# A change to a kernel

A Trainium2 kernel in raw Bass. Each change is traced through the code before it is run; then its result is given, and at the end why.

## The inputs

From the reference program:

~~~python
kernel_name = 'mk_early_fusion_d1_tok_img1024_r4_230333'
~~~

The reference program's inputs, by name, type and shape:

~~~text
x: float32 [64, 3, 96, 96]
txt: float32 [64, 32, 256]
L0_tok_W_lin: float32 [256, 768]
L0_tok_b_lin: float32 [256]
L0_tok_class_token: float32 [1, 1, 256]
L0_tok_position_embeddings: float32 [1, 37, 256]
L0_attn_W_dq: float32 [256, 64]
L0_attn_W_uq: float32 [64, 256]
L0_attn_q_ln_g: float32 [64]
L0_attn_q_ln_b: float32 [64]
L0_attn_W_dkv: float32 [256, 64]
L0_attn_W_ukv: float32 [64, 512]
L0_attn_kv_ln_g: float32 [64]
L0_attn_kv_ln_b: float32 [64]
L0_attn_W_o: float32 [256, 256]
L0_ffn_w12: float32 [8, 1024, 256]
L0_ffn_w3: float32 [8, 256, 512]
L0_ffn_gate_w: float32 [8, 256]
~~~

## The kernel

This version passes the check below. Parts that the changes do not touch are left out, as marked.

~~~python
import concourse.bass as bass
from concourse import mybir
from contextlib import ExitStack
P = 128
BATCH, IMG, TXT = 64, 36, 32
S = 1 + IMG + TXT
TOKENS = BATCH * S
HEAD_ROWS = 5
BODY = 32
SPLIT = P // HEAD_ROWS
BODY_TILES = BATCH * BODY // P
HEAD_TILES = -(-BATCH // SPLIT)
TOKEN_TILES = 2 * BODY_TILES + HEAD_TILES
PADDED = TOKEN_TILES * P
D = 256
F = 768
FK = F // P
DK = D // P
EMBEDDED = BODY_TILES + HEAD_TILES
HEADS, DH = 16, 16
PAIR = 2 * S
PAIRS = HEADS // 2
ROWS = 8
SLOTS = -(-S // ROWS)
KEYS = [3 * ROWS, 6 * ROWS, S]
# ... lines 26 to 31 stand in the diff
E = 8
# ... lines 33 to 38 stand in the diff
ROW = D + E
EPS = 1e-5
UNROLL = 8
MASKED = -1e30
def build(nc, patches, txt, w_lin, pos_tiled, offset_tiled, w_down, gamma, beta, w_uq, w_uk, w_uv, w_o, w_o_rows, w12, w3, out):
    fp32 = mybir.dt.float32
    i32 = mybir.dt.int32
    ALU = mybir.AluOpType
    ACT = mybir.ActivationFunctionType
    AX = mybir.AxisListType
    normed_rows = nc.dram_tensor("normed_rows", [PADDED, D], fp32, kind="Internal").ap()
    prob_rows = nc.dram_tensor("prob_rows", [PADDED, E], fp32, kind="Internal").ap()
    ctx = ExitStack()
    with ctx:
        def sem(name):
            return ctx.enter_context(nc.semaphore(name))
        def sb(stack, name, shape, dt=fp32):
            return stack.enter_context(nc.sbuf_tensor(name, shape, dt))
        def ps(stack, name, shape, dt=fp32):
            return stack.enter_context(nc.psum_tensor(name, shape, dt))
        W3 = sb(ctx, "W3", [P, E * HK * D])
        W12 = [sb(ctx, "W12_0", [P, E * 2 * HID])]
        scores_all = sb(ctx, "scores_all", [P, TOKEN_TILES, E])
        ident = sb(ctx, "ident", [P, P])
        consts_ready = sem("consts_ready")
        pads_cleared = sem("pads_cleared")
        before = sb(ctx, "before", [P, P])
# ... lines 66 to 73 left out
        store = sb(ctx, "store", [P, 4 * ROW + 3 * D])
# ... lines 75 to 78 left out
        until_gate(nc, sb, ps, sem, locals())
        route_and_experts(nc, ctx, sb, ps, sem, locals())
def until_gate(nc, sb, ps, sem, env):
    with ExitStack() as ctx:
        absorbed = sb(ctx, "absorbed", [P, PAIRS // 2, P])
        w_v = sb(ctx, "w_v", [P, P])
        w_o_sb = sb(ctx, "w_o_sb", [P, DK, ROW])
        minus_half = sb(ctx, "minus_half", [P, 2])
        zero_rows = sb(ctx, "zero_rows", [P, D])
        c_t = sb(ctx, "c_t", [P, TOKENS + ROWS])
        rows = sb(ctx, "rows", [P, TOKEN_TILES, ROW])
        c_swap = sb(ctx, "c_swap", [P, 4, SPAN])
# ... lines 91 to 97 stand in the diff
        output(nc, sb, ps, sem, env)
def after(eng, semaphore, value):
    if not (isinstance(value, int) and value <= 0):
        eng.wait_ge(semaphore, value)
def run_steps(eng, body, head, end, total, cycle=2):
    def peeled(n, count):
        body(n, n % cycle, lambda k: 0 <= n - k < count)
# ... lines 105 to 107 left out
    with eng.Fori(0, (end - head) // UNROLL) as i:
        for j in range(UNROLL):
            body(i * UNROLL + (head + j), (head + j) % cycle, lambda k: True)
# ... lines 111 to 117 left out
def tokens_of(t):
    if t < BODY_TILES:
        return t * (P // BODY), P // BODY, HEAD_ROWS, BODY
    if t < 2 * BODY_TILES:
        return (t - BODY_TILES) * (P // BODY), P // BODY, 1 + IMG, TXT
    b = (t - 2 * BODY_TILES) * SPLIT
    return b, min(SPLIT, BATCH - b), 0, HEAD_ROWS
# ... lines 125 to 127 left out
def load_swapped(sp, env, c):
    c_swap, c_t, keys_in = env["c_swap"], env["c_t"], env["keys_in"]
    for k in range(2):
        sp.dma_start(c_swap[k * PROJ:(k + 1) * PROJ, c % 4, :],
                     c_t[(1 - k) * PROJ:(2 - k) * PROJ, c * CHUNK * S:c * CHUNK * S + SPAN]).then_inc(keys_in[c % 4], 16)
# ... lines 133 to 140 stand in the diff
    for i, t in enumerate(WITH_PATCH):
        if i < BODY_TILES:
            ORDER.append(BODY_TILES + i)
        ORDER.append(t)
    PATCH_NO = {t: i for i, t in enumerate(WITH_PATCH)}
    N = len(ORDER)
    LOADS = 8
    PARTS = [1, 3, 4, 4, 4]
    PART_OF = [q for q, many in enumerate(PARTS) for _ in range(many)]
    with ExitStack() as ctx:
        patch_sb = [env["W12"][0][:, n * FK * P:(n + 1) * FK * P].rearrange("p (k t) -> p k t", k=FK) for n in range(LOADS)]
# ... lines 152 to 154 left out
        at = (FK + 4) * D
# ... lines 156 to 211 left out
        def _(sp):
            sp.dma_start(w_lin_sb[:, :, :], env["w_lin"].rearrange("(k p) d -> p k d", p=P)).then_inc(w_lin_in, 16)
            for m in range(EMBEDDED):
                if m >= LOADS:
                    sp.wait_ge(emb_mm, m - LOADS + 1)
                sp.dma_start(patch_sb[m % LOADS][:, :, :].rearrange("p k t -> p (k t)"),
                             patches[:, m * FK * P:(m + 1) * FK * P]).then_inc(patch_in[m % LOADS], 16)
                if m == 0:
                    sp.dma_start(base_sb[:, :, :], env["pos_tiled"].rearrange("(f p) d -> p f d", p=P)).then_inc(base_in, 16)
                    sp.dma_start(offset_sb[:, :, :], env["offset_tiled"].rearrange("(f p) d -> p f d", p=P)).then_inc(base_in, 16)
# ... lines 222 to 227 left out
            sp.dma_start(w_o_sb[:, :, 0:D], env["w_o"].rearrange("(k p) d -> p k d", p=P)).then_inc(later_in, 16)
            needed = [HEADS_AT, *range(5), *range(BODY_TILES, BODY_TILES + 5)]
            sp.wait_ge(c_t_cleared, 1)
            sp.wait_ge(ct_copied, max(ORDER.index(t) for t in needed) + 1)
            for c in range(4):
                load_swapped(sp, env, c)
            sp.wait_ge(later_in, 16 * 3)
        @block.gpsimd
        def _(pool):
            pool.memset(ident[:, :], 0.0).then_inc(consts_ready, 1)
            pool.memset(minus_half[:, :], -0.5).then_inc(consts_ready, 1)
            pool.memset(center[:, 1, :], -1.0 / D).then_inc(consts_ready, 1)
            pool.wait_ge(consts_ready, 3)
            pool.affine_select(out=ident[:, :], in_=ident[:, :], compare_op=ALU.not_equal, fill=1.0, base=0,
                               pattern=[[-1, P]], channel_multiplier=1).then_inc(consts_ready, 1)
            pool.memset(zero_rows[:, :], 0.0).then_inc(consts_ready, 1)
# ... lines 244 to 252 stand in the diff
                if active(2):
                    n = s - 2
                    pool.wait_ge(spread_z_done, n + 1)
                    after(pool, cn_ready, n - 1)
                    pool.tensor_tensor(rstd[n % 2][:, :], spread_z[n % 2][:, :], minus_half[:, :],
                                       ALU.pow).then_inc(rstd_done, 1)
                    pool.tensor_copy(rows[:, ORDER[n], D:ROW], z_sb[n % 3][:, P:WIDE]).then_inc(logits_kept, 1)
            steps(body)
        @block.scalar
        def _(act):
# ... lines 263 to 273 left out
            def body(s, active):
                if s == 3:
                    act.wait_ge(absorbed_done, 1)
                    act.activation(absorbed[:, :, :].rearrange("p h d -> p (h d)"), ps_absorbed[:, :],
                                   ACT.Copy).then_inc(absorbed_copied, 1)
                    act.wait_ge(gated_done, 1)
                    act.activation(w_o_sb[:, :, D:ROW], ps_gated, ACT.Copy).then_inc(gated_copied, 1)
                    act.wait_ge(affine_in, 32)
                if active(0):
                    act.wait_ge(xt_done, s + 1)
                    after(act, z_done, s - 1)
                    act.activation(x_t[s % 2][:, :, :], ps_xt[s % 2], ACT.Copy).then_inc(xt_copied, 1)
                if active(5):
                    n = s - 5
                    b, many, first, length = tokens_of(ORDER[n])
                    act.wait_ge(ct_done, n + 1)
                    by_batch = c_t[:, 0:TOKENS].rearrange("p (b s) -> p b s", s=S)
                    act.activation(by_batch[:, b:b + many, first:first + length],
                                   ps_ct[n % 2][:, 0:many * length].rearrange("p (b s) -> p b s", b=many),
                                   ACT.Identity, bias=beta_sb[:, 0:1], scale=gamma_sb[:, 0:1]).then_inc(ct_copied, 1)
                if active(1):
                    n = s - 1
                    act.wait_ge(z_copied, n + 1)
                    after(act, spread_z_done, n - 1)
                    for g in range(2):
                        act.activation(squares[n % 2][:, g, :], z_sb[n % 3][:, g * PROJ:(g + 1) * PROJ], ACT.Square,
                                       accum_out=sum_sq[n % 2][:, g:g + 1]).then_inc(squared, 1)
# ... lines 301 to 356 left out
        def _(pe):
# ... lines 358 to 365 left out
            def body(s, active):
# ... lines 367 to 372 left out
                if active(1):
# ... lines 374 to 378 left out
                    for k in range(DK):
                        mm = pe.matmul(ps_z[n % 2], x_t[n % 2][:, k, :], w_c[:, k, :], start=(k == 0), stop=(k == DK - 1))
                    mm.then_inc(z_done, 1)
                if active(5):
# ... lines 383 to 389 left out
                    pe.transpose(ps_ct[n % 2], cn[n % 3][:, :, :].rearrange("p g c -> p (g c)"),
                                 ident[:, :]).then_inc(ct_done, 1)
                if s == 2:
                    pe.wait_ge(heads_in, 32)
                    for h in range(HEADS):
                        pair, o = h // 2, h % 2
                        part = slice(pair // 2 % 2 * PROJ, (pair // 2 % 2 + 1) * PROJ)
                        at = (pair // 4 * 2 + pair % 2) * P + o * PROJ
                        mm = pe.matmul(ps_absorbed[part, at:at + PROJ], wq_heads[:, h, :], wk_heads[:, h, :],
                                       start=True, stop=True)
                    mm.then_inc(absorbed_done, 1)
                    pe.wait_ge(w_o_in, 16)
                    for k in range(DK):
                        for j in range(DK):
                            mm = pe.matmul(ps_gated[:, k, :], w_o_rows_sb[:, j, k * P:(k + 1) * P], w_c[:, j, P:WIDE],
                                           start=(j == 0), stop=(j == DK - 1))
                    mm.then_inc(gated_done, 1)
                if with_patch(s + 2):
# ... lines 408 to 411 left out
                    after(pe, emb_added, m - 1)
                    for k in range(FK):
                        mm = pe.matmul(ps_emb[m % 2], patch_sb[m % LOADS][:, k, :], w_lin_sb[:, k, :],
                                       start=(k == 0), stop=(k == FK - 1))
                    mm.then_inc(emb_mm, 1)
# ... lines 417 to 442 stand in the diff
        zero_marked, masked_done, max_done, shifted, exp_done = (
            sem("zero_marked"), sem("masked_done"), sem("max_done"), sem("shifted"), sem("exp_done"))
# ... lines 445 to 621 stand in the diff
            dve.tensor_scalar(lane_i[:, 1:2], lane_i[:, 0:1], 3, None, ALU.arith_shift_right).then_inc(lanes_made, 1)
            dve.tensor_copy(lane[:, 0:1], lane_i[:, 0:1]).then_inc(lanes_made, 1)
            dve.wait_ge(lanes_made, 2)
            dve.tensor_copy(lane[:, 1:2], lane_i[:, 1:2]).then_inc(lanes_made, 1)
            dve.wait_ge(lanes_made, 3)
            dve.scalar_tensor_tensor(lane[:, 2:3], lane[:, 1:2], -float(ROWS), lane[:, 0:1], ALU.mult,
                                     ALU.add).then_inc(lanes_made, 1)
# ... lines 629 to 668 stand in the diff
    out, rows, scores_all, minus_half, w_o_sb, o_t = (
        env[n] for n in ("out", "rows", "scores_all", "minus_half", "w_o_sb", "o_t"))
    with ExitStack() as ctx:
        iota_i = sb(ctx, "iota_i", [P, 2 * P + E + TILES + TOKEN_TILES], env["i32"])
        h_out, xn2, h_stored, xn2_stored = (env[n] for n in ("h_out", "xn2", "h_stored", "xn2_stored"))
# ... lines 674 to 678 left out
        ps_wo = [ps(ctx, f"ps_wo{n}", [P, 512])[:, 0:ROW] for n in range(4)]
# ... lines 680 to 689 left out
        def _(sp):
            for t in range(N):
                sp.wait_ge(h_out_ready, t + 1)
                sp.dma_start(out[t * P:(t + 1) * P, :], h_out[t % 4][:, 0:D]).then_inc(h_stored[t % 4], 16)
                if t >= 2:
                    sp.wait_ge(xn2_ready, t - 1)
                    sp.dma_start(normed_rows[(t - 2) * P:(t - 1) * P, :], xn2[(t - 2) % 3][:, :]).then_inc(xn2_stored[(t - 2) % 3], 16)
            for t in range(N - 2, N):
                sp.wait_ge(xn2_ready, t + 1)
                sp.dma_start(normed_rows[t * P:(t + 1) * P, :], xn2[t % 3][:, :]).then_inc(xn2_stored[t % 3], 16)
        @block.gpsimd
        def _(pool):
# ... lines 702 to 705 left out
            at = 0
# ... lines 707 to 727 left out
            def body(s, active):
                if active(3):
                    t = s - 3
                    act.wait_ge(shift2_done, t + 1)
                    after(act, xn2_stored[t % 3], 16 * (t // 3))
                    act.activation(scores_all[:, t, :], h_out[t % 4][:, D:ROW], ACT.Copy,
                                   scale=rstd2[t % 3][:, 0:1]).then_inc(gate_copied, 1)
                    act.activation(xn2[t % 3][:, :], h_out[t % 4][:, 0:D], ACT.Identity, bias=shift2[t % 2][:, 0:1],
                                   scale=rstd2[t % 3][:, 0:1]).then_inc(xn2_ready, 1)
# ... lines 737 to 747 left out
            def body(s, active):
                if active(0):
                    dve.wait_ge(wo_done, s + 1)
                    after(dve, h_stored[s % 4], 16 * (s // 4))
                    after(dve, xn2_ready, s - 3)
                    n = real_rows(s)
                    dve.tensor_tensor(h_out[s % 4][0:n, :], ps_wo[s % 4][0:n, :], rows[0:n, s, :],
                                      ALU.add).then_inc(h_out_ready, 1)
                if active(1):
                    t = s - 1
                    dve.wait_ge(stats2_done, t + 1)
                    after(dve, shift2_done, t - 2)
                    dve.bn_aggr(mv2[t % 3][:, :], stats2[t % 2][:, :]).then_inc(mv2_done, 1)
                if active(2):
                    t = s - 2
                    dve.wait_ge(rstd2_done, t + 1)
                    after(dve, xn2_ready, t - 1)
                    dve.scalar_tensor_tensor(shift2[t % 2][:, :], mv2[t % 3][:, 0:1], -1.0, rstd2[t % 3][:, :], ALU.mult,
                                             ALU.mult).then_inc(shift2_done, 1)
                if active(0):
                    dve.wait_ge(h_out_ready, s + 1)
                    dve.bn_stats(stats2[s % 2][:, :], h_out[s % 4][:, 0:D]).then_inc(stats2_done, 1)
                if active(1):
                    t = s - 1
                    dve.wait_ge(mv2_done, t + 1)
                    after(dve, rstd2_done, t - 1)
                    dve.tensor_scalar(spread2[t % 2][:, :], mv2[t % 3][:, 1:2], EPS, None, ALU.add).then_inc(spread2_done, 1)
            steps(body)
def route_and_experts(nc, outer, sb, ps, sem, env):
    fp32, i32, ALU, ACT, AX = env["fp32"], env["i32"], env["ALU"], env["ACT"], env["AX"]
    out, normed_rows, prob_rows, scores_all, ident = (
        env[n] for n in ("out", "normed_rows", "prob_rows", "scores_all", "ident"))
    tie_rank, before, real, ones, tile_no, token_f, place, trash_row, made = (
        env[n] for n in ("tie_rank", "before", "real", "ones", "tile_no", "token_f", "place", "trash_row", "made"))
    NT = TOKEN_TILES
    BUNCH = 7
    ctx = ExitStack()
    with ctx:
        W12 = [*env["W12"], sb(ctx, "W12_1", [P, E * 2 * HID])]
# ... lines 787 to 792 left out
        both = sb(ctx, "both", [P, NT, E])
# ... lines 794 to 838 left out
        weights_in = sem("weights_in")
# ... lines 840 to 856 left out
        HEAD, END, ALL = 8, TILES - 4, TILES + 2
        BUNCHES = [(t, n) for t in range(0, NT, BUNCH) for n in range(TOP)]
        def spread(table, g, width):
            t, n = BUNCHES[g]
            return table[:, n, t:t + BUNCH].unsqueeze(2).to_broadcast([P, BUNCH, width])
        def expert_of(eng, t):
            at = tile_expert_i[0:1, t:t + 1] if isinstance(t, int) else tile_expert_i[0:1, bass.ds(t, 1)]
            return eng.value_load(at, min_val=0, max_val=E - 1)
# ... lines 865 to 870 stand in the diff
        @block.gpsimd
        def _(pool):
            last_row = pool.to_reg(OUT_ROWS - 1)
            last_token = pool.to_reg(PADDED - 1)
            def gather(par, index):
# ... lines 876 to 887 left out
            def body(s, par, active):
                if active(-AHEAD):
                    known = s + AHEAD + 1 if isinstance(s, int) else pool.to_reg(s + AHEAD + 1)
                    turned = s + 1 if isinstance(s, int) else pool.to_reg(s + 1)
                    pool.wait_ge(slots_ready, 1)
                    pool.wait_ge(source_known, known)
                    pool.wait_ge(xt_done, turned)
# ... lines 895 to 922 left out
        def _(dve):
# ... lines 924 to 1010 left out
            def body(s, par, active):
# ... lines 1012 to 1018 left out
                if active(1):
# ... lines 1020 to 1023 left out
                    dve.tensor_tensor(hidden_t[1 - par][:, :, :].rearrange("p c t -> p (c t)"), gated[:, :],
                                      ps_h[1 - par][:, 1, :], ALU.mult).then_inc(hidden_ready, 1)
                if active(2):
                    t = s - 2
                    after(dve, y_added, 16 * (t - 1) if isinstance(t, int) else (t - 1) * 16)
# ... lines 1029 to 1033 left out
                    dve.wait_ge(weight_known, t + 1)
                    after(dve, y_added, 16 * (t - 1) if isinstance(t, int) else (t - 1) * 16)
                    dve.tensor_scalar(y_sb[par][:, :], ps_y[par][:, 0:D], weight[par][:, 0:1], None,
                                      ALU.mult).then_inc(y_ready, 1)
            peeled = run_steps(dve, body, HEAD, END, TILES)
            for s in range(END, ALL):
# ... lines 1040 to 1049 stand in the diff
                act.wait_ge(tile_marked, g + 1)
                after(act, bunch_added, g - 1)
                for i in range(BUNCH):
                    act.activation(at_tile[g % 2][:, i, :], in_tile[g % 2][:, i, :], ACT.Copy,
                                   scale=token_f[:, t + i:t + i + 1]).then_inc(token_marked, 1)
            act.activation(warm[0:1, 0:1], ones[0:1, 0:1], ACT.Silu)
            def body(s, par, active):
                def copy_turned():
                    act.wait_ge(xt_done, s + 1)
                    after(act, h_done, s - 1)
                    act.activation(x_t[par][:, :, :], ps_xt[:, :, :], ACT.Copy).then_inc(xt_copied, 1)
                def stage_weights():
                    expert = expert_of(act, s)
                    after(act, h_done, s - 1)
                    for k in range(DK):
                        last = act.activation(w_tile[par][:, k, :], W12[k][:, bass.ds(expert * (2 * HID), 2 * HID)], ACT.Copy)
                    last.then_inc(w_staged, 1)
                if active(0):
                    if isinstance(s, int) and s == 0:
                        stage_weights()
                        copy_turned()
                    else:
                        copy_turned()
                        stage_weights()
                if active(1):
                    act.wait_ge(gate_done, s)
# ... lines 1076 to 1082 stand in the diff
        @block.tensor
        def _(pe):
            pe.wait_ge(both_ready, 1)
            pe.wait_ge(made, 15)
            choice = both[:, :, :].rearrange("p b e -> p (b e)")
            pe.matmul(ps_prefix, before[:, :], choice, start=True, stop=True)
            pe.matmul(ps_total, ones[:, :], choice, start=True, stop=True).then_inc(prefix_done, 1)
            for g, (t, n) in enumerate(BUNCHES):
                pe.wait_ge(row_marked, g + 1)
                for i in range(BUNCH):
                    used = real_rows(t + i)
                    pe.wait_ge(token_marked, g * BUNCH + i + 1)
                    mm = pe.matmul(ps_owner, at_row[g % 2][0:used, i, :], at_tile[g % 2][0:used, i, :],
                                   start=(g == 0 and i == 0), stop=(g == len(BUNCHES) - 1 and i == BUNCH - 1))
                mm.then_inc(bunch_added, 1)
            pe.wait_ge(slots_ready, 1)
            pe.wait_ge(tile_expert_ready, 1)
            def body(s, par, active):
                if active(2):
                    down_expert = expert_of(pe, s - 2)
                if active(0):
                    pe.wait_ge(x_loaded[par], 16 * (s // 2 + 1) if isinstance(s, int) else (s - par + 2) * 8)
                    after(pe, xt_copied, s)
                    for k in range(DK):
                        mm = pe.transpose(ps_xt[:, k, :], x_in[par][:, k * P:(k + 1) * P], ident[:, :])
                    mm.then_inc(xt_done, 1)
                if active(1):
# ... lines 1110 to 1113 left out
                    for half in range(2):
                        for c in range(HK):
                            for k in range(DK):
                                mm = pe.matmul(ps_h[1 - par][:, half, c * P:(c + 1) * P],
# ... lines 1118 to 1147 left out
    half = BODY_TILES // 2
# ... lines 1149 to 1184 left out
    body, text = y[0:per].reshape(BATCH, BODY, D), y[per:2 * per].reshape(BATCH, TXT, D)
    head = y[2 * per:PADDED].reshape(HEAD_TILES, P, D)[:, 0:SPLIT * HEAD_ROWS].reshape(HEAD_TILES * SPLIT, HEAD_ROWS, D)
    return np.concatenate([head[0:BATCH], body, text], axis=1)
~~~

## The check

Each version is built for the chip and then run in the instruction-level simulator with its race detector on. The run must end, and the outputs must be finite and agree with the reference within bounds. A version can fail by a data race, a semaphore race, a deadlock, NaN or inf, wrong values, a read of memory that it has not written, or a refusal by the build. The simulator fills memory that was never written with NaN and refuses most reads of bytes that still belong to an earlier tile.

## Change 1, to the kernel above

~~~diff
--- before.py
+++ after.py
@@ -26,6 +26,7 @@
 OFFSETS = [3 * sum(KEYS[:k]) for k in range(3)]
 WIDTH = 3 * sum(KEYS)
 REACH = S + SLOTS * ROWS
+TURNED = 2 * SLOTS * P
 CHUNK = 4
 SPAN = CHUNK * S + REACH - PAIR
 PROJ = D // 4
@@ -33,6 +34,7 @@
 TOP = 2
 HID = 512
 HK = HID // P
+EARLY = 3
 TILES = (TOKENS * TOP - E) // P + E
 OUT_ROWS = PADDED + P
 WIDE = P + E
@@ -91,7 +93,6 @@
         keys_in = [sem(f"keys_in{n}") for n in range(4)]
         o_t = sb(ctx, "o_t", [P, DK, PADDED])
         v_sb = [sb(ctx, f"v_sb{n}", [S, HEADS // 2, 4, DH]) for n in range(4)]
-        p_t = [sb(ctx, f"p_t{n}", [S, SLOTS * P]) for n in range(2)]
         env = {**env, **locals()}
         front(nc, sb, ps, sem, env)
         attention(nc, sb, ps, sem, env)
@@ -133,8 +134,8 @@
 def front(nc, sb, ps, sem, env):
     ALU, ACT, AX = env["ALU"], env["ACT"], env["AX"]
     patches, txt, ident, rows, c_t = (env[n] for n in ("patches", "txt", "ident", "rows", "c_t"))
-    absorbed, w_v, w_o_sb, minus_half, o_t, v_sb, p_t, zero_rows, consts_ready = (
-        env[n] for n in ("absorbed", "w_v", "w_o_sb", "minus_half", "o_t", "v_sb", "p_t", "zero_rows", "consts_ready"))
+    absorbed, w_v, w_o_sb, minus_half, o_t, v_sb, zero_rows, consts_ready = (
+        env[n] for n in ("absorbed", "w_v", "w_o_sb", "minus_half", "o_t", "v_sb", "zero_rows", "consts_ready"))
     HEADS_AT = 2 * BODY_TILES
     WITH_PATCH = [HEADS_AT, *range(BODY_TILES // 2), HEADS_AT + 1, *range(BODY_TILES // 2, BODY_TILES), HEADS_AT + 2]
     ORDER = []
@@ -244,9 +245,7 @@
             pool.memset(c_t[:, TOKENS:TOKENS + ROWS], 0.0).then_inc(c_t_cleared, 1)
             for n in range(4):
                 pool.memset(v_sb[n][:, :, :, :], 0.0).then_inc(consts_ready, 1)
-            for n in range(2):
-                pool.memset(p_t[n][:, :], 0.0).then_inc(consts_ready, 1)
-            pool.wait_ge(consts_ready, 11)
+            pool.wait_ge(consts_ready, 9)
             pool.wait_ge(base_in, 32)
             pool.tensor_tensor(base_sb[:, :, :], base_sb[:, :, :], offset_sb[:, :, :], ALU.add).then_inc(base_ready, 1)
             def body(s, active):
@@ -417,26 +416,29 @@
             steps(body)
 def attention(nc, sb, ps, sem, env):
     ALU, ACT, AX = env["ALU"], env["ACT"], env["AX"]
-    absorbed, w_v, c_t, c_swap, keys_in, o_t, v_sb, p_t, ident = (
-        env[n] for n in ("absorbed", "w_v", "c_t", "c_swap", "keys_in", "o_t", "v_sb", "p_t", "ident"))
+    absorbed, w_v, c_t, c_swap, keys_in, o_t, v_sb, ident = (
+        env[n] for n in ("absorbed", "w_v", "c_t", "c_swap", "keys_in", "o_t", "v_sb", "ident"))
+    GROUPS = [(o, k) for o in range(2) for k in range(3)]
     with ExitStack() as ctx:
         g_sb = [sb(ctx, f"g_sb{n}", [P, 2, SLOTS, PAIRS, ROWS]) for n in range(2)]
         blocked = sb(ctx, "blocked", [P, WIDTH])
-        key_rank = sb(ctx, "key_rank", [P, WIDTH], env["i32"])
+        masked = sb(ctx, "masked", [P, 2, WIDTH])
         lane_i = sb(ctx, "lane_i", [P, 2], env["i32"])
         lane = sb(ctx, "lane", [P, 3])
-        masked = sb(ctx, "masked", [P, WIDTH])
-        probs = [*(env["store"][:, n * WIDTH:(n + 1) * WIDTH] for n in range(3)), sb(ctx, "probs3", [P, WIDTH])]
-        row_max = sb(ctx, "row_max", [P, SLOTS])
-        row_sum = sb(ctx, "row_sum", [P, SLOTS])
-        inv_sum = [sb(ctx, f"inv_sum{n}", [P, SLOTS]) for n in range(2)]
-        ps_s = [ps(ctx, f"ps_s{n}", [P, 512]) for n in range(2)]
-        ps_g = [ps(ctx, f"ps_g{n}", [P, 512])[:, 0:2 * REACH].rearrange("p (h t) -> p h t", h=2) for n in range(2)]
-        ps_pt = [ps(ctx, f"ps_pt{n}", [P, 512]) for n in range(2)]
-        ps_vo = ps(ctx, "ps_vo", [P, 2, 512])
-        ps_v = ps_vo[0:S, :, 0:P]
-        ps_o = ps_vo[:, 1, D:D + DK * SLOTS * ROWS].rearrange("p (u q) -> p u q", u=DK)
+        key_rank = sb(ctx, "key_rank", [P, WIDTH], env["i32"])
+        probs = [*(env["store"][:, n * 2 * WIDTH:(n + 1) * 2 * WIDTH].rearrange("p (o c) -> p o c", o=2) for n in range(2)),
+                 sb(ctx, "probs2", [P, 2, WIDTH])[:, :, :]]
+        p_t = [env["W12"][0][0:S, E * 2 * HID - (n + 1) * TURNED:E * 2 * HID - n * TURNED] for n in range(2)]
+        row_max = sb(ctx, "row_max", [P, 2, SLOTS])
+        row_sum = sb(ctx, "row_sum", [P, 2, SLOTS])
+        inv_sum = [sb(ctx, f"inv_sum{n}", [P, 2, SLOTS]) for n in range(2)]
+        ps_s = [ps(ctx, f"ps_s{n}", [P, 2, 512]) for n in range(2)]
+        ps_gv = ps(ctx, "ps_gv", [P, 2, 512])
+        ps_g = [ps_gv[:, k, 0:2 * REACH].rearrange("p (h t) -> p h t", h=2) for k in range(2)]
+        ps_v = ps_gv[0:S, :, 0:2 * P].rearrange("p k (i c) -> p i k c", i=2)
+        ring = [ps(ctx, f"ring{n}", [P, 512]) for n in range(2)]
         ranks_made, lanes_made, blocked_made = sem("ranks_made"), sem("lanes_made"), sem("blocked_made")
+        pt_cleared = sem("pt_cleared")
         g_done, g_copied = sem("g_done"), sem("g_copied")
         v_done, v_copied = sem("v_done"), sem("v_copied")
         scores_done = sem("scores_done")
@@ -445,177 +447,209 @@
         sum_done, inv_done, probs_ready = sem("sum_done"), sem("inv_done"), sem("probs_ready")
         pt_done, pt_copied = sem("pt_done"), sem("pt_copied")
         o_done, o_copied = sem("o_done"), sem("o_copied")
-        ALL = BATCH + 6
+        NP = BATCH // 2
         block = ctx.enter_context(nc.Block())
-        def run(eng, body):
-            for s in range(ALL):
-                body(s, s % 4, lambda k: 0 <= s - k < BATCH)
+        def run(body):
+            for s in range(NP + 4):
+                body(s, lambda k: 0 <= s - k < NP)
         def by_slot(tile, k):
-            return tile[:, OFFSETS[k]:OFFSETS[k] + 3 * KEYS[k]].rearrange("p (j c) -> p j c", j=3)
+            return tile[:, :, OFFSETS[k]:OFFSETS[k] + 3 * KEYS[k]].rearrange("p o (j c) -> p o j c", j=3)
+        def over_keys(tile, k):
+            return tile[:, :, 3 * k:3 * k + 3].unsqueeze(3).to_broadcast([P, 2, 3, KEYS[k]])
+        def turned_bank(s, r):
+            return ring[(7 * s + (r + 1 if r else 0)) % 2]
+        def sums_bank(s):
+            return ring[(7 * s + 1) % 2][:, 0:4 * SLOTS * ROWS].rearrange("p (i u q) -> p i u q", i=2, u=DK)
         @block.sync
         def _(sp):
             out, zero_rows, pads_cleared = (env[n] for n in ("out", "zero_rows", "pads_cleared"))
             W3, early_in = env["W3"], sem("early_in")
             for c in range(3, BATCH // CHUNK):
                 if c >= 4:
-                    sp.wait_ge(scores_done, (c - 3) * CHUNK)
+                    sp.wait_ge(v_done, (c - 3) * CHUNK // 2)
                     load_swapped(sp, env, c)
                 if c < 3 + E:
                     e = c - 3
                     sp.dma_start(W3[:, e * HK * D:(e + 1) * HK * D].rearrange("p (c d) -> p c d", c=HK),
                                  env["w3"][e].rearrange("(c p) d -> p c d", p=P)).then_inc(early_in, 16)
-                    sp.dma_start(env["W12"][0][:, e * 2 * HID:(e + 1) * 2 * HID],
-                                 env["w12"][e, 0:P, :]).then_inc(early_in, 16)
-            sp.wait_ge(early_in, 16 * E * 2)
+                    if e < EARLY:
+                        sp.dma_start(env["W12"][0][:, e * 2 * HID:(e + 1) * 2 * HID],
+                                     env["w12"][e, 0:P, :]).then_inc(early_in, 16)
+            sp.wait_ge(early_in, 16 * (E + EARLY))
             sp.dma_start(out[PADDED:OUT_ROWS, :], zero_rows[:, :]).then_inc(pads_cleared, 16)
             sp.wait_ge(pads_cleared, 16)
         @block.gpsimd
         def _(pool):
             pool.iota(lane_i[:, 0:1], pattern=[[0, 1]], base=0, channel_multiplier=1).then_inc(ranks_made, 1)
             for k in range(3):
-                pool.iota(by_slot(key_rank, k), pattern=[[-ROWS, 3], [1, KEYS[k]]], base=-3 * ROWS * k,
+                pool.iota(key_rank[:, OFFSETS[k]:OFFSETS[k] + 3 * KEYS[k]].rearrange("p (j c) -> p j c", j=3),
+                          pattern=[[-ROWS, 3], [1, KEYS[k]]], base=-3 * ROWS * k,
                           channel_multiplier=0).then_inc(ranks_made, 1)
-            def body(s, quarter, active):
-                par = quarter % 2
-                if active(3):
-                    b = s - 3
-                    inverted = b + 1 if isinstance(b, int) else pool.to_reg(b + 1)
-                    pool.wait_ge(inv_done, inverted)
-                    x = probs[(quarter - 3) % 4]
+            for n in range(2):
+                pool.memset(p_t[n], 0.0).then_inc(pt_cleared, 1)
+            pool.wait_ge(pt_cleared, 2)
+            def body(s, active):
+                if active(2):
+                    m = s - 2
+                    pool.wait_ge(inv_done, m + 1)
                     for k in range(3):
-                        last = pool.tensor_tensor(
-                            by_slot(x, k), by_slot(x, k),
-                            inv_sum[1 - par][:, 3 * k:3 * k + 3].unsqueeze(2).to_broadcast([P, 3, KEYS[k]]), ALU.mult)
+                        last = pool.tensor_tensor(by_slot(probs[m % 3], k), by_slot(probs[m % 3], k),
+                                                  over_keys(inv_sum[m % 2], k), ALU.mult)
                     last.then_inc(probs_ready, 1)
-            run(pool, body)
+            run(body)
         @block.scalar
         def _(act):
-            def body(s, quarter, active):
-                par = quarter % 2
-                def copy_projected(k):
-                    act.wait_ge(g_done, s + 1)
-                    if k == 0 and par == 0:
-                        after(act, scores_done, s - 2)
-                    h = 4 * par + 2 * k
-                    for a in range(2):
+            def body(s, active):
+                def copy_projected(half):
+                    act.wait_ge(g_done, 2 * s + half + 1)
+                    if half == 0:
+                        after(act, scores_done, s - 1)
+                    for k in range(2):
+                        h = 4 * half + 2 * k
+                        for a in range(2):
+                            last = act.activation(
+                                g_sb[s % 2][:, a, :, h:h + 2, :].rearrange("p j h q -> p h j q"),
+                                ps_g[k][:, :, a * S:a * S + SLOTS * ROWS].rearrange("p h (j q) -> p h j q", q=ROWS),
+                                ACT.Copy)
+                    last.then_inc(g_copied, 1)
+                def copy_turned(r):
+                    m, (o, k) = s - 3, GROUPS[r]
+                    act.wait_ge(pt_done, 6 * m + r + 1)
+                    if r == 0:
+                        after(act, o_done, m - 1)
+                        if m == 0:
+                            act.wait_ge(pt_cleared, 2)
+                    at = (o * SLOTS + 3 * k) * P
+                    act.activation(p_t[m % 2][0:KEYS[k], at:at + 3 * P], turned_bank(s, r)[0:KEYS[k], 0:3 * P],
+                                   ACT.Copy).then_inc(pt_copied, 1)
+                if active(0):
+                    copy_projected(0)
+                if active(2):
+                    m = s - 2
+                    act.wait_ge(shifted, m + 1)
+                    act.activation(probs[m % 3], probs[m % 3], ACT.Exp, scale=float(DH) ** -0.5).then_inc(exp_done, 1)
+                if active(3):
+                    copy_turned(0)
+                if active(0):
+                    copy_projected(1)
+                if active(4):
+                    m = s - 4
+                    act.wait_ge(o_done, m + 1)
+                    sums = sums_bank(s)
+                    places = [(2 * BODY_TILES + b // SPLIT) * P + b % SPLIT * HEAD_ROWS for b in (2 * m, 2 * m + 1)]
+                    if places[1] == places[0] + HEAD_ROWS:
+                        act.activation(
+                            o_t[:, :, places[0]:places[0] + 2 * HEAD_ROWS].rearrange("p u (i r) -> p i u r", i=2),
+                            sums[:, :, :, 0:HEAD_ROWS], ACT.Copy)
+                    else:
+                        for i in range(2):
+                            act.activation(o_t[:, :, places[i]:places[i] + HEAD_ROWS], sums[:, i, :, 0:HEAD_ROWS], ACT.Copy)
+                    by_kind = o_t[:, :, 0:2 * BODY_TILES * P].rearrange("p u (g b r) -> p u g b r", g=2, r=BODY)
+                    for i in range(2):
+                        last = act.activation(by_kind[:, :, :, 2 * m + i, :],
+                                              sums[:, i, :, HEAD_ROWS:S].rearrange("p u (g r) -> p u g r", g=2), ACT.Copy)
+                    last.then_inc(o_copied, 1)
+                if active(3):
+                    m = s - 3
+                    copy_turned(1)
+                    act.wait_ge(v_done, m + 1)
+                    after(act, o_done, m - 1)
+                    for i in range(2):
                         last = act.activation(
-                            g_sb[quarter // 2][:, a, :, h:h + 2, :].rearrange("p j h q -> p h j q"),
-                            ps_g[k][:, :, a * S:a * S + SLOTS * ROWS].rearrange("p h (j q) -> p h j q", q=ROWS), ACT.Copy)
-                    last.then_inc(g_copied, 1)
-                def copy_turned(k):
-                    b = s - 5
-                    act.wait_ge(pt_done, 3 * b + k + 1)
-                    if k == 0:
-                        after(act, o_done, b - 1)
-                    act.activation(p_t[b % 2][0:KEYS[k], 3 * k * P:(3 * k + 3) * P],
-                                   ps_pt[(b + k) % 2][0:KEYS[k], 0:3 * P], ACT.Copy).then_inc(pt_copied, 1)
-                if active(5):
-                    copy_turned(0)
-                    copy_turned(1)
-                if active(0):
-                    copy_projected(0)
-                    copy_projected(1)
-                if active(2):
-                    b = s - 2
-                    act.wait_ge(v_done, b + 1)
-                    after(act, o_done, b - 3)
-                    act.activation(v_sb[b % 4][:, :, 0:4:3, :].rearrange("p (k g) i d -> p k g i d", k=2),
-                                   ps_v.rearrange("p k (g i d) -> p k g i d", i=2, d=DH), ACT.Copy).then_inc(v_copied, 1)
-                if active(5):
-                    copy_turned(2)
-                if active(3):
-                    b = s - 3
-                    act.wait_ge(shifted, b + 1)
-                    x = probs[b % 4]
-                    act.activation(x[:, :], x[:, :], ACT.Exp, scale=float(DH) ** -0.5).then_inc(exp_done, 1)
-                if active(5):
-                    b = s - 5
-                    act.wait_ge(o_done, b + 1)
-                    at = (2 * BODY_TILES + b // SPLIT) * P + b % SPLIT * HEAD_ROWS
-                    act.activation(o_t[:, :, at:at + HEAD_ROWS], ps_o[:, :, 0:HEAD_ROWS], ACT.Copy)
-                    by_kind = o_t[:, :, 0:2 * BODY_TILES * P].rearrange("p u (g b r) -> p u g b r", g=2, r=BODY)
-                    act.activation(by_kind[:, :, :, b, :], ps_o[:, :, HEAD_ROWS:S].rearrange("p u (g r) -> p u g r", g=2),
-                                   ACT.Copy).then_inc(o_copied, 1)
-            run(act, body)
+                            v_sb[2 * (m % 2) + i][:, :, 0:4:3, :].rearrange("p (k g) i d -> p k g i d", k=2),
+                            ps_v[:, i, :, :].rearrange("p k (g i d) -> p k g i d", i=2, d=DH), ACT.Copy)
+                    last.then_inc(v_copied, 1)
+                    for r in range(2, 6):
+                        copy_turned(r)
+            run(body)
         @block.tensor
         def _(pe):
-            def body(s, quarter, active):
-                par = quarter % 2
+            def keys_of(b, o, width):
+                if o:
+                    return c_t[PROJ:P, b * S:b * S + width]
+                at = b % CHUNK * S
+                return c_swap[0:PROJ, b // CHUNK % 4, at:at + width]
+            def body(s, active):
+                def project(half):
+                    b = 2 * s
+                    if half == 0:
+                        if b % CHUNK == 0:
+                            pe.wait_ge(keys_in[b // CHUNK % 4], 32 * (b // (4 * CHUNK) + 1))
+                        after(pe, v_copied, s - 3)
+                    after(pe, g_copied, 2 * s + half)
+                    at = b % CHUNK * S
+                    for h in range(2):
+                        pe.matmul(ps_g[0][:, h, :], absorbed[0:PROJ, 2 * half + h, :], c_t[0:PROJ, b * S:b * S + REACH],
+                                  start=True, stop=True)
+                        mm = pe.matmul(ps_g[1][:, h, :], absorbed[PROJ:P, 2 * half + h, :],
+                                       c_swap[PROJ:P, b // CHUNK % 4, at:at + REACH], start=True, stop=True)
+                    mm.then_inc(g_done, 1)
                 def scores():
-                    b, buf = s - 2, (quarter - 2) % 4 // 2
-                    pe.wait_ge(g_copied, s * 2 - 2 if b % 2 else s * 2)
-                    after(pe, masked_done, b - 1)
+                    m = s - 1
+                    pe.wait_ge(g_copied, 2 * m + 2)
+                    after(pe, masked_done, m - 1)
                     for j in range(SLOTS):
                         k = j // 3
                         col = OFFSETS[k] + (j % 3) * KEYS[k]
-                        for o in range(2):
+                        for i, o in ((0, 0), (1, 1), (1, 0), (0, 1)):
                             half = slice(o * PROJ, (o + 1) * PROJ)
-                            mm = pe.matmul(ps_s[par][half, col:col + KEYS[k]],
-                                           g_sb[buf][half, par, j, :, :].rearrange("p h q -> p (h q)"),
-                                           keys_of(b, o, KEYS[k]), start=True, stop=True)
+                            mm = pe.matmul(ps_s[m % 2][i * PROJ:(i + 1) * PROJ, o, col:col + KEYS[k]],
+                                           g_sb[m % 2][half, i, j, :, :].rearrange("p h q -> p (h q)"),
+                                           keys_of(2 * m + i, o, KEYS[k]), start=True, stop=True)
                     mm.then_inc(scores_done, 1)
-                def keys_of(b, o, width):
-                    if o:
-                        return c_t[PROJ:P, b * S:b * S + width]
-                    at = b % CHUNK * S
-                    return c_swap[0:PROJ, b // CHUNK % 4, at:at + width]
-                def project():
-                    if s % CHUNK == 0:
-                        pe.wait_ge(keys_in[s // CHUNK % 4], 32 * (s // (4 * CHUNK) + 1))
-                    pair = s - par
-                    at = pair % CHUNK * S
-                    after(pe, g_copied, 2 * s)
-                    for h in range(2):
-                        pe.matmul(ps_g[0][:, h, :], absorbed[0:PROJ, 2 * par + h, :], c_t[0:PROJ, pair * S:pair * S + REACH],
-                                  start=True, stop=True)
-                        mm = pe.matmul(ps_g[1][:, h, :], absorbed[PROJ:P, 2 * par + h, :],
-                                       c_swap[PROJ:P, pair // CHUNK % 4, at:at + REACH], start=True, stop=True)
-                    mm.then_inc(g_done, 1)
-                def values():
-                    b = s - 2
-                    after(pe, v_copied, b)
-                    after(pe, o_copied, b - 3)
-                    for k in range(2):
-                        mm = pe.matmul(ps_v[:, k, :], keys_of(b, k, S), w_v[k * PROJ:(k + 1) * PROJ, :], start=True, stop=True)
-                    mm.then_inc(v_done, 1)
-                def turn(k):
-                    b = s - 5
-                    if k == 0:
-                        pe.wait_ge(probs_ready, b + 1)
-                    after(pe, pt_copied, 3 * b + k - 1)
+                def turn(r):
+                    m, (o, k) = s - 3, GROUPS[r]
+                    if r == 0:
+                        pe.wait_ge(probs_ready, m + 1)
+                        after(pe, pt_copied, 6 * m - 1)
+                    elif r == 2:
+                        after(pe, o_copied, m)
+                    else:
+                        pe.wait_ge(pt_copied, 6 * m + max(r - 2, 0) + (1 if r == 1 else 0))
                     for j in range(3):
                         at = OFFSETS[k] + j * KEYS[k]
-                        mm = pe.transpose(ps_pt[(b + k) % 2][0:KEYS[k], j * P:(j + 1) * P],
-                                          probs[b % 4][:, at:at + KEYS[k]], ident[:, :])
+                        mm = pe.transpose(turned_bank(s, r)[0:KEYS[k], j * P:(j + 1) * P],
+                                          probs[m % 3][:, o, at:at + KEYS[k]], ident[:, :])
                     mm.then_inc(pt_done, 1)
+                def values():
+                    m = s - 3
+                    pe.wait_ge(g_copied, min(2 * s + 2, 2 * NP))
+                    after(pe, v_copied, m)
+                    for i in range(2):
+                        for k in range(2):
+                            mm = pe.matmul(ps_v[:, i, k, :], keys_of(2 * m + i, k, S), w_v[k * PROJ:(k + 1) * PROJ, :],
+                                           start=True, stop=True)
+                    mm.then_inc(v_done, 1)
                 def times_v():
-                    b = s - 5
-                    pe.wait_ge(v_copied, min(b + 4, BATCH))
-                    pe.wait_ge(pt_copied, 3 * b + 3)
-                    after(pe, o_copied, b)
-                    turned = p_t[b % 2][:, :].rearrange("k (j c q) -> k j c q", j=SLOTS, q=ROWS)
-                    for u in range(DK):
-                        for i in range(2):
-                            for g in range(4):
-                                mm = pe.matmul(ps_o[32 * g:32 * g + 32, u, :],
-                                               v_sb[b % 4][:, 4 * u + g, 2 * i:2 * i + 2, :],
-                                               turned[:, :, PAIRS * i + 4 * u + g, :],
-                                               start=(i == 0), stop=(i == 1))
+                    m = s - 4
+                    pe.wait_ge(v_copied, m + 1)
+                    pe.wait_ge(pt_copied, 6 * m + 6)
+                    turned = p_t[m % 2].rearrange("k (o j i c q) -> k o j i c q", o=2, j=SLOTS, i=2, q=ROWS)
+                    for i in range(2):
+                        for u in range(DK):
+                            for o in range(2):
+                                for g in range(4):
+                                    mm = pe.matmul(sums_bank(s)[32 * g:32 * g + 32, i, u, :],
+                                                   v_sb[2 * (m % 2) + i][:, 4 * u + g, 2 * o:2 * o + 2, :],
+                                                   turned[:, o, :, i, 4 * u + g, :],
+                                                   start=(o == 0), stop=(o == 1))
                     mm.then_inc(o_done, 1)
-                if active(5):
+                if active(0):
+                    project(0)
+                if active(1):
+                    scores()
+                if active(3):
                     turn(0)
+                if active(0):
+                    project(1)
+                if active(4):
+                    times_v()
+                if active(3):
                     turn(1)
-                if active(0):
-                    project()
-                if active(2):
                     values()
-                if active(5):
-                    turn(2)
-                if active(2):
-                    scores()
-                if active(5):
-                    times_v()
-            run(pe, body)
+                    for r in range(2, 6):
+                        turn(r)
+            run(body)
         @block.vector
         def _(dve):
             dve.wait_ge(ranks_made, 4)
@@ -629,40 +663,38 @@
             dve.wait_ge(lanes_made, 4)
             dve.tensor_scalar(blocked[:, :], key_rank[:, :], lane[:, 2:3], None, ALU.is_gt).then_inc(blocked_made, 1)
             dve.wait_ge(blocked_made, 1)
-            def body(s, quarter, active):
-                par = quarter % 2
+            blocked_twice = blocked[:, :].unsqueeze(1).to_broadcast([P, 2, WIDTH])
+            def body(s, active):
+                if active(1):
+                    m, x = s - 1, probs[(s - 1) % 3]
+                    dve.wait_ge(scores_done, m + 1)
+                    dve.scalar_tensor_tensor(masked[:, :, :], ps_s[m % 2][:, :, 0:WIDTH], 0.0, blocked_twice, ALU.is_equal,
+                                             ALU.max).then_inc(zero_marked, 1)
                 if active(2):
-                    b, x = s - 2, probs[(quarter - 2) % 4]
-                    dve.wait_ge(scores_done, b + 1)
-                    dve.scalar_tensor_tensor(masked[:, :], ps_s[par][:, 0:WIDTH], 0.0, blocked[:, :], ALU.is_equal,
-                                             ALU.max).then_inc(zero_marked, 1)
-                if active(3):
-                    b3, x3 = s - 3, probs[(quarter - 3) % 4]
-                    dve.wait_ge(exp_done, b3 + 1)
+                    e, y = s - 2, probs[(s - 2) % 3]
+                    dve.wait_ge(exp_done, e + 1)
                     for k in range(3):
-                        last = dve.tensor_reduce(row_sum[:, 3 * k:3 * k + 3], by_slot(x3, k), AX.X, ALU.add)
+                        last = dve.tensor_reduce(row_sum[:, :, 3 * k:3 * k + 3], by_slot(y, k), AX.X, ALU.add)
                     last.then_inc(sum_done, 1)
+                if active(1):
+                    dve.wait_ge(zero_marked, m + 1)
+                    after(dve, pt_done, (m - 2) * 6)
+                    dve.scalar_tensor_tensor(x, masked[:, :, :], MASKED, ps_s[m % 2][:, :, 0:WIDTH], ALU.mult,
+                                             ALU.add).then_inc(masked_done, 1)
                 if active(2):
-                    dve.wait_ge(zero_marked, b + 1)
-                    after(dve, pt_done, (b - 3) * 3)
-                    dve.scalar_tensor_tensor(x[:, :], masked[:, :], MASKED, ps_s[par][:, 0:WIDTH], ALU.mult,
-                                             ALU.add).then_inc(masked_done, 1)
-                if active(3):
-                    dve.wait_ge(sum_done, b3 + 1)
-                    after(dve, probs_ready, s - 4)
-                    dve.reciprocal(inv_sum[1 - par][:, :], row_sum[:, :]).then_inc(inv_done, 1)
-                if active(2):
-                    dve.wait_ge(masked_done, b + 1)
+                    dve.wait_ge(sum_done, e + 1)
+                    after(dve, probs_ready, e - 1)
+                    dve.reciprocal(inv_sum[e % 2][:, :, :], row_sum[:, :, :]).then_inc(inv_done, 1)
+                if active(1):
+                    dve.wait_ge(masked_done, m + 1)
                     for k in range(3):
-                        last = dve.tensor_reduce(row_max[:, 3 * k:3 * k + 3], by_slot(x, k), AX.X, ALU.max)
+                        last = dve.tensor_reduce(row_max[:, :, 3 * k:3 * k + 3], by_slot(x, k), AX.X, ALU.max)
                     last.then_inc(max_done, 1)
-                    dve.wait_ge(max_done, b + 1)
+                    dve.wait_ge(max_done, m + 1)
                     for k in range(3):
-                        last = dve.tensor_tensor(by_slot(x, k), by_slot(x, k),
-                                                 row_max[:, 3 * k:3 * k + 3].unsqueeze(2).to_broadcast([P, 3, KEYS[k]]),
-                                                 ALU.subtract)
+                        last = dve.tensor_tensor(by_slot(x, k), by_slot(x, k), over_keys(row_max, k), ALU.subtract)
                     last.then_inc(shifted, 1)
-            run(dve, body)
+            run(body)
 def output(nc, sb, ps, sem, env):
     ALU, ACT = env["ALU"], env["ACT"]
     normed_rows = env["normed_rows"]
@@ -865,6 +897,11 @@
         block = ctx.enter_context(nc.Block())
         @block.sync
         def _(sp):
+            for e in range(E):
+                for k in range(DK):
+                    if k or e >= EARLY:
+                        sp.dma_start(W12[k][:, e * 2 * HID:(e + 1) * 2 * HID],
+                                     env["w12"][e, k * P:(k + 1) * P, :]).then_inc(weights_in, 16)
             sp.wait_ge(probs_known, 1)
             sp.dma_start(prob_rows.rearrange("(p t) e -> p t e", p=P), dense[0][:, :, :]).then_inc(probs_stored, 16)
             sp.wait_ge(probs_stored, 16)
@@ -1040,10 +1077,6 @@
                 peeled(s, TILES)
         @block.scalar
         def _(act):
-            for k in range(1, DK):
-                for e in range(E):
-                    act.dma_start(W12[k][:, e * 2 * HID:(e + 1) * 2 * HID],
-                                  env["w12"][e, k * P:(k + 1) * P, :]).then_inc(weights_in, 16)
             act.wait_ge(gap_ready, 1)
             act.activation(small[:, :], small[:, :], ACT.Exp).then_inc(gap_exp, 1)
             for g, (t, n) in enumerate(BUNCHES):
@@ -1076,7 +1109,7 @@
                     after(act, hidden_ready, s - 1)
                     act.activation(gated[:, :], ps_h[1 - par][:, 0, :], ACT.Silu).then_inc(silu_done, 1)
             act.wait_ge(tile_expert_ready, 1)
-            act.wait_ge(weights_in, 16 * E)
+            act.wait_ge(weights_in, 16 * (2 * E - EARLY))
             peeled = run_steps(act, body, HEAD, END, TILES)
             for s in range(END, ALL):
                 peeled(s, TILES)
~~~

### Trace

1. The hunks, in order.
 - Constants: `TURNED = 2*9*128 = 2304`, `EARLY = 3`.
 - `until_gate`, `front`: the two `p_t` tensors and their two memsets go; `pool.wait_ge(consts_ready, 11)` becomes 9.
 - `attention` buffers: `masked`, `probs`, `row_max`, `row_sum` and `inv_sum` hold two heads. `p_t` moves into `W12[0]`. PSUM becomes `ps_s` (2 x 2 banks), `ps_gv` (2 banks), `ring` (2 banks). `pt_cleared` is new.
 - SP: `c_swap` reloads wait on `v_done`; only three `w12` blocks are loaded early.
 - Pool, ACT, PE, DVE: one step per pair of batches, 36 steps, six turned groups per pair.
 - `route_and_experts`: the `w12` loads for k = 1 move from ACT to SP, which also issues the k = 0 blocks not loaded early; the wait becomes `16*(2E-EARLY)`.

2. Constants on Pool. Increments before the wait are three memsets, `affine_select`, `zero_rows` and four `v_sb`, so 9. The new value matches. Any wait on `consts_ready` by another engine stands in left-out lines.

3. Space. `p_t` frees 9216 bytes per partition. `masked` and the private `probs2` each add 1692, and the small statistics add 144, so attention shrinks. `store` has 4*264+3*256 = 1824 columns, and two `probs` take 4*423 = 1692. PSUM is 4+2+2 = 8 banks, exactly the 16 KiB.

4. Does `p_t` meet the early weights? `p_t` covers columns 3584 to 8191; the early loads cover 0 to 3071. These are disjoint. `pool.memset(p_t[n], 0.0)` gives `pt_cleared` 2, and ACT waits for 2 at m = 0 before its first copy. Rows past `KEYS[k]` therefore read as zero in `times_v`.

5. SP. Load c replaces chunk c-4, pairs 2c-8 and 2c-7. Its wait is `v_done >= 2(c-3)`, whose last pair is 2c-7. `values` is the last reader of the chunk in PE order, and the Trainium skill's TensorE page says MATMULs complete in program order. Early loads are 8+3 = 11, matching `16 * (E + EARLY)`. Last c = 15 waits for 24 of 32, reachable.

6. Projection and values in `ps_gv`. Project(0) at step s waits for `g_copied` 2s and `v_copied` s-3, which covers pair s-4, whose values were written at step s-1. `values` waits for `g_copied` 2s+2, capped at 64 for s >= 32. Each overwrite follows the copy out. `g_sb[s % 2]` waits for `scores_done` s-1, which is pair s-2. Bounds: b = 62 reads to 4278+141 = 4419 of 4424; `c_swap` to 138+141 = 279 = SPAN.

7. Scores. Row tile `o` writes bank `o`, and column half `i` selects partitions. Could two row tiles meet in one bank x quadrant? No, because the bank index is `o`. `ps_s[m % 2]` waits for `masked_done` m-1, pair m-2. Each group is a single start/stop matmul, so clearing bits costs nothing.

8. DVE and Pool. `probs[m % 3]` is rewritten after `pt_done >= 6(m-2)`, all six turns of pair m-3. Inverses wait for `probs_ready` e-1, which frees pair e-2's slot. The new operands have at most three free dimensions, and each `scalar_tensor_tensor` takes one PSUM tensor. Nothing open here.

9. The ring. Positions in step s are 7s for r = 0, 7s+1 for the sums, 7s+2 for r = 1, 7s+3 for r = 2, 7s+4 for r = 3, 7s+5 for r = 4, 7s+6 for r = 5. Equal parity means one bank. PE issues in that same order, so every use must follow the copy out of the use two positions back. `copy_turned(r)` brings `pt_copied` to 6m+r+1.
 - r = 0: two back is r = 4 of pair m-1, count 6m-1. The code waits for 6m-1.
 - Sums: two back is r = 5 of pair s-4, count 6(s-4)+6. The code waits for it.
 - r = 1: two back is r = 0, count 6m+1. The code gives 6m+0+1.
 - r = 2: two back is the sums of pair m-1, `o_copied >= m`. This matches.
 - r = 3: two back is r = 1, so 6m+2 is required. `6 * m + max(r - 2, 0) + (1 if r == 1 else 0)` gives 6m+1.
 - r = 4: 6m+3 required, 6m+2 given.
 - r = 5: 6m+4 required, 6m+3 given.

10. Does another wait cover r = 3? Take s = 3, m = 0. Banks by `turned_bank`: r = 0 is 21%2 = 1, r = 1 is 23%2 = 1, r = 2 is 24%2 = 0, r = 3 is 25%2 = 1. PE does turn(1), then `values` (waits `g_copied >= 8`, `v_copied` 0 skipped), then turn(2) (`o_copied` 0 skipped), then turn(3) with `pt_copied >= 1`, already passed before turn(1). ACT's `copy_projected(1)`, which makes `g_copied` 8, comes before its `copy_turned(1)`. So nothing makes PE wait for the read of `ring[1]` in `copy_turned(1)` before turn(3) writes it.

11. A middle trip, s = 10, m = 7. `values` waits for `g_copied` 22 and `v_copied` 7, turn(2) for `o_copied` 7. On ACT all of these come before `copy_turned(1)` of pair 7. Turn(3) waits for `pt_copied` 43, the copy of r = 0, while r = 1 makes 44. Both use `ring[0]` (72%2 and 74%2), partitions 0 up, columns 0 to 383. The write and the read are unordered again. Turn(4) waits for 44 while `copy_turned(2)` makes 45; turn(5) waits for 45 while `copy_turned(3)` makes 46. The last trip, s = 34, m = 31, has the same gaps.

12. The opposite direction closes: ACT waits for `pt_done` 6m+r+1 before each read. The missing edge is only from copy to overwrite. The Trainium skill's PSUM page says a TensorE write and a ScalarE read of one bank x quadrant at once raise a collision, with no stall by the chip.

13. Remaining places. `v_sb[2*(m%2)+i]` and `p_t[m % 2]` wait for `o_done` m-1, pair m-2. In `times_v`, each column quadrant closes its o = 0, 1 group before the next u. The split head place for b = 24, 25 is handled by the `else`. No cycle appears: each engine's waits name earlier work in the others' order. Late weights: 8 for k = 1 plus 5 for k = 0 give 13 = 2*8-3.

14. Weighing. The only fault found is the wait of turns 3, 4 and 5, short by one. It is present for every pair and does not depend on the schedule to be unordered; a detector meets it at s = 3 between `copy_turned(1)` and turn(3). Wrong values would be a consequence, behind the race. The forecast is a data race on a PSUM ring bank.

Verdict before the run: it fails with a data race (chance of passing: 4 in 100).

### Result

The version failed with a data race.

~~~text
PsumBankConflict: PSUM bank conflict (core 0): PE WRITE(ring1) and the earlier Activation READ(ring1) both use PSUM bank 7, partitions 0-31, and nothing orders them: the earlier instruction is Activation instruction #188 and engine PE is only synchronized with Activation instructions through #187.
Prior Instruction I-2090 : ACT Activation wait:S[pt_done]>=2 out=[dt.float32@W12_0_set+6272:[[8192, 48], [1, 384]]] in=[dt.float32@ring1_set:[[512, 48], [1, 384]], 0, 1, 0] func=ActivationFunctionType.Copy  update:S[pt_copied]++1
Current Instruction I-3296 :  PE Matmult wait:S[pt_copied]>=1 out=[dt.float32@ring1_set:[[512, 24], [1, 128]]] in=[dt.float32@ident_set:[[128, 128], [1, 128]], dt.float32@store_set+423:[[1824, 128], [1, 24]]] start_tensor_calc=True stop_tensor_calc=True is_transpose=True tile_size=(128, 32) tile_position=(0, 0) 
~~~

## Trying a fix

Steps 9 and 10 found this. The PE write, waiting for `pt_copied` >= 1 and reading `store_set+423` (o = 1), is turn(3) of pair 0. Activation #188, waiting for `pt_done` >= 2 and writing `W12_0_set+6272`, is `copy_turned(1)`. Turns 3, 4 and 5 each need a count one higher.

~~~diff
--- before.py
+++ after.py
@@ -606,5 +606,5 @@
                         after(pe, o_copied, m)
                     else:
-                        pe.wait_ge(pt_copied, 6 * m + max(r - 2, 0) + (1 if r == 1 else 0))
+                        pe.wait_ge(pt_copied, 6 * m + max(r - 1, 1))
                     for j in range(3):
                         at = OFFSETS[k] + j * KEYS[k]
~~~

The new counts are 6m+1 for r = 1 and 6m+2, 6m+3, 6m+4 for r = 3, 4, 5, so each overwrite follows the copy out of its bank. No cycle arises: `copy_turned(r - 2)` needs only an earlier turn, and `values` is issued before turn(2). The remaining risk is a fault elsewhere, behind the race, such as in the moved weight loads or left-out waits. The other printed counts hold. Chance of passing: 87 in 100.

The patched version passed the check.

The run confirms the new counts in the simulator; the patched version was not run on a chip. It cures the fault, adding no more order than each overwrite needs and keeping the change whole. The forecast's "needs only an earlier turn" is too narrow: in ACT's order `copy_turned(1)` also stands behind `o_done`, and `copy_turned(2)` behind `v_done`. PE issues `times_v` and `values` before turn(2), so there is still no cycle.

## Why change 1 failed

From the code, a write into this two-bank ring must come after the copy of the use two positions back. Here no other wait gives turns 3, 4 and 5 that order, so their wait on `pt_copied` must name at least the count which that copy makes. Before the change that wait was `after(pe, pt_copied, 3 * b + k - 1)`: turn k followed the copy of turn k-2, whose count is 3b + (k-2) + 1. The new expression left out that last one for r = 3, 4 and 5.

A chip run would be exposed too (not run): turn(3) may overwrite data before it is copied.

The trace in hindsight. The forecast was right. Step 9 decided it, by listing each ring use two positions back against the `pt_copied` count; step 10 named the very pair in the message, and step 11 showed the gap recurring at m = 7. Steps 9, 10 and 11 hold. Step 2 left other waits on `consts_ready` to left-out lines, and step 13's "No cycle appears" was asserted without a trip by hand. The patched version, which differs from the failing one only in this wait, ran to its end and passed, which settles both for the simulator. The trace did not test the late `w12` loads against the `p_t` columns they overwrite; the same pass shows no reported fault there.

To carry over. When several uses rotate through a small ring of PSUM banks, write out the issue order with each use's bank, and check that every overwrite is ordered after the copy of the previous use of that bank, by a wait for at least the count which that copy makes or by another chain of waits.
